# A change to a kernel

A Trainium2 kernel in raw Bass. Each change is traced through the code before it is run; then its result is given, and at the end why.

## The inputs

From the reference program:

~~~python
kernel_name = 'mk_dlrm_tower_d1_rec_r8_2623c5'
~~~

The reference program's inputs, by name, type and shape:

~~~text
dense_ctx: float32 [512, 16]
ids: int32 [512, 40]
tbl_0: float32 [125000, 64]
tbl_1: float32 [12500, 64]
tbl_2: float32 [1000, 64]
tbl_3: float32 [1000, 64]
tbl_4: float32 [1000, 64]
tbl_5: float32 [125000, 64]
tbl_6: float32 [1250, 64]
tbl_7: float32 [12500, 64]
tbl_8: float32 [1250, 64]
tbl_9: float32 [12500, 64]
tbl_10: float32 [12500, 64]
tbl_11: float32 [125000, 64]
tbl_12: float32 [1000, 64]
tbl_13: float32 [12500, 64]
tbl_14: float32 [1250, 64]
tbl_15: float32 [12500, 64]
tbl_16: float32 [1250, 64]
tbl_17: float32 [1000, 64]
tbl_18: float32 [1250, 64]
tbl_19: float32 [1250, 64]
tbl_20: float32 [1250, 64]
tbl_21: float32 [1250, 64]
tbl_22: float32 [1250, 64]
tbl_23: float32 [1250, 64]
tbl_24: float32 [1000, 64]
tbl_25: float32 [1250, 64]
tbl_26: float32 [12500, 64]
tbl_27: float32 [1000, 64]
tbl_28: float32 [1000, 64]
tbl_29: float32 [1000, 64]
tbl_30: float32 [1250, 64]
tbl_31: float32 [1250, 64]
tbl_32: float32 [1000, 64]
tbl_33: float32 [1000, 64]
tbl_34: float32 [1000, 64]
tbl_35: float32 [1000, 64]
tbl_36: float32 [1000, 64]
tbl_37: float32 [1000, 64]
tbl_38: float32 [1250, 64]
tbl_39: float32 [1250, 64]
W_top1: float32 [796, 512]
b_top1: float32 [512]
W_top2: float32 [512, 256]
b_top2: float32 [256]
W_top3: float32 [256, 1]
L0_rec_W: float32 [780, 64, 64]
~~~

## The kernel

This version passes the check below.

~~~python
from contextlib import ExitStack
import concourse.bass as bass
from concourse import mybir
F32 = mybir.dt.float32
I32 = mybir.dt.int32
I16 = mybir.dt.int16
BF16 = mybir.dt.bfloat16
ALU = mybir.AluOpType
ACT = mybir.ActivationFunctionType
ROWS = 128
BANK = 512
FIELDS = 40
DIM = 64
BATCH = 512
DENSE = 16
CHUNKS = BATCH // ROWS
UNITS = FIELDS // 2
QUAD = 32
ROUND = 4
DUO_SLOTS = 3
PROD_ROUNDS = 4
PROD_SLOTS = PROD_ROUNDS * ROUND
LAG = 2
GATHER_SLOTS = 6
W_SLOTS = 8
PAIRED = 14
QUADS = (UNITS - PAIRED) // 2
BLOCK_ROUNDS = QUAD // 4
GATHER_LEAD = 8
FOLDED = range(11, 18)
GATHERED_FIRST = 24
def pair_index(i, j):
    return i * FIELDS - i * (i + 1) // 2 + (j - i - 1)
HOT_FIELDS = [2, 3, 4, 12, 17, 24, 27, 28]
HOT_UNITS = len(HOT_FIELDS) // 2
LANES = 128
WARM_UP = 8
PARTS = 3
FIELD_ORDER = HOT_FIELDS + [f for f in range(FIELDS) if f not in HOT_FIELDS]
def fields_of(u):
    return FIELD_ORDER[2 * u], FIELD_ORDER[2 * u + 1]
class Plan:
    def __init__(self):
        pairs = []
        for u in range(PAIRED):
            pairs += [("pair", k, u) for k in range(u - u % 2)]
            if u % 4 == 3:
                pairs += self.mixed(u)
        full = len(pairs) // ROUND
        self.rounds = [pairs[i * ROUND:(i + 1) * ROUND] for i in range(full)]
        self.quad_start = []
        inside = pairs[full * ROUND:]
        for c in range(QUADS):
            u = PAIRED + 2 * c
            self.quad_start.append(len(self.rounds))
            if u % 4 == 2:
                inside += self.mixed(u + 1)
            if len(inside) == ROUND:
                self.rounds.append(inside)
                inside = []
            for k in range(0, u, 2):
                self.rounds.append([("low", k, c), ("low", k + 1, c), ("high", k, c), ("high", k + 1, c)])
        if inside:
            self.rounds.append(inside)
        assert all(len(r) == ROUND for r in self.rounds[:-1])
        self.duos = [d for r in self.rounds for d in r]
        self.blocks = -(-len(self.rounds) // BLOCK_ROUNDS)
        assert len(self.rounds) == BLOCK_ROUNDS * (self.blocks - 1) + 1 and ROUND * 4 + DENSE == QUAD
        self.gather_after = self.gather_times()
        self.added = []
        for r in range(self.quad_start[0] + 2, len(self.rounds)):
            if self.is_quad(r) and self.gather_after[-1] <= ROUND * (r + 1):
                self.added.append(r)
    def gather_times(self):
        parts = 2 * CHUNKS
        after = [0] * GATHERED_FIRST + list(range(1, parts * (UNITS - HOT_UNITS) - GATHERED_FIRST + 1))
        for u in range(HOT_UNITS + GATHERED_FIRST // parts, UNITS):
            assert after[parts * (u + 1 - HOT_UNITS) - 1] + GATHER_LEAD <= self.transposed_at(u)
        for u in range(HOT_UNITS + GATHER_SLOTS, UNITS):
            assert after[parts * (u - HOT_UNITS)] > self.transposed_at(u - GATHER_SLOTS)
        return after
    def mixed(self, u):
        return [(f"mix{n}", u - 3, u) for n in range(3)]
    def by_pe(self, u):
        return len([v for v in range(HOT_UNITS, u + 1) if v not in FOLDED])
    def is_quad(self, r):
        return self.rounds[r][0][0] == "low"
    def first_round(self, u):
        if u >= PAIRED:
            return self.quad_start[(u - PAIRED) // 2]
        return next(d for d, duo in enumerate(self.duos) if u in duo[1:]) // ROUND
    def transposed_at(self, u):
        if u <= HOT_UNITS:
            return 0
        if u >= FOLDED.start:
            gathered = 2 * CHUNKS * (u + 1 - HOT_UNITS) - GATHERED_FIRST + GATHER_LEAD
            return max(ROUND * -(-gathered // ROUND), self.transposed_at(u - 1) // ROUND * ROUND + ROUND)
        return next(d for d, duo in enumerate(self.duos) if u in duo[1:])
    def tile_pairs(self, d, half):
        kind, k, c = self.duos[d]
        if kind.startswith("mix"):
            row, columns = self.mixture(kind, k)[half]
            return tuple((fields_of(row)[half], fields_of(unit)[field], slice(0, DIM)) for unit, field in columns)
        i = fields_of(k)[half]
        if kind == "pair":
            return tuple((i, j, slice(0, DIM)) for j in fields_of(c))
        part = slice(0, DIM // 2) if kind == "low" else slice(DIM // 2, DIM)
        u = PAIRED + 2 * c
        return tuple((i, j, part) for j in fields_of(u) + fields_of(u + 1))
    def mixture(self, kind, k):
        m = k + 2
        return {
            "mix0": ((k, ((k + 1, 0), (k + 1, 1))), (m, ((m + 1, 0), (m + 1, 1)))),
            "mix1": ((m, ((m, 1), (m + 1, 1))), (k, ((k, 0), (k + 1, 0)))),
            "mix2": ((m + 1, ((m, 0), (m + 1, 1))), (k + 1, ((k, 1), (k + 1, 0)))),
        }[kind]
    def place(self, d, half):
        r, n = divmod(d, ROUND)
        row = 4 * (r % BLOCK_ROUNDS)
        if not self.is_quad(r):
            row += 2 * (n // 2)
        return r // BLOCK_ROUNDS, 2 * (n % 2) + half, row
def dlrm_tower(nc, ids, hot_ids, lane_rows, tables, w1_in, w2_in, head_in, dense_in, w_in, identity, selector, out):
    plan = Plan()
    NBLK = plan.blocks
    H1 = w1_in.shape[2]
    H2 = w2_in.shape[2]
    M1, M2 = H1 // ROWS, H2 // ROWS
    with ExitStack() as ctx:
        def sb(name, shape, dt=F32):
            return ctx.enter_context(nc.sbuf_tensor(name, shape, dt))
        def psum(name, shape):
            return ctx.enter_context(nc.psum_tensor(name, shape, F32))
        def sem(name):
            return ctx.enter_context(nc.semaphore(name))
        ids_sb = sb("ids_sb", [ROWS, CHUNKS, FIELDS], I32)
        ident = sb("ident", [ROWS, ROWS])
        select = sb("select", [ROWS, 2, 2 * QUAD])
        per_lane = lane_rows.shape[1]
        lane_rows_sb = sb("lane_rows_sb", [LANES, per_lane])
        gathered = sb("gathered", [ROWS, GATHER_SLOTS, CHUNKS, 2 * DIM])
        x = sb("x", [ROWS, UNITS, BATCH])
        x_mix = sb("x_mix", [ROWS, 4, BATCH])
        x_quad = sb("x_quad", [ROWS, 2 * QUADS, BATCH])
        x_fold = sb("x_fold", [ROWS, 2, CHUNKS, 2 * DIM])
        w = sb("w", [ROWS, W_SLOTS, ROUND, ROWS])
        prod = sb("prod", [ROWS, PROD_SLOTS, 2, BATCH])
        zT = sb("zT", [ROWS, NBLK, BATCH])
        last_z = sb("last_z", [ROWS, BATCH])
        zeros = last_z[:, :].bitcast(BF16)
        w1 = sb("w1", [ROWS, NBLK, H1])
        w2 = sb("w2", [ROWS, M1, H2])
        head = sb("head", [ROWS, M1 + M2 + M2 * QUAD])
        y_out = sb("y_out", [ROWS, BATCH // 4])
        hot = [prod[:, n // 2, n % 2, :].bitcast(BF16) for n in range(PROD_SLOTS)]
        hot += [x[:, u, :].bitcast(BF16) for u in range(HOT_UNITS, UNITS)]
        hot_tables = [prod[:, PROD_SLOTS - 1 - u, :, :] for u in range(HOT_UNITS)]
        hot_ids_sb = [prod[:, PROD_SLOTS - 1 - HOT_UNITS - u // 2, u % 2, :].bitcast(I16) for u in range(HOT_UNITS)]
        hot_rest = [x_quad[:, 2 * u:2 * u + 2, :] for u in range(QUADS)] + [zT[:, 0:2, :]]
        hot_last = [zT[:, 2 + u, :].bitcast(BF16) for u in range(HOT_UNITS)]
        assert HOT_UNITS * per_lane <= len(hot) and HOT_UNITS <= len(hot_rest) and 2 + HOT_UNITS < NBLK
        h1 = [prod[:, m // 2, m % 2, :] for m in range(M1)]
        h2 = [prod[:, M1 // 2 + m // 2, m % 2, :] for m in range(M2)]
        batch_halves = [slice(0, BATCH // 2), slice(BATCH // 2, BATCH)]
        b1, b2, w3 = head[:, 0:M1], head[:, M1:M1 + M2], head[:, M1 + M2:]
        y_ps = psum("y_ps", [ROWS, DUO_SLOTS, 2, BANK])
        z_ps = psum("z_ps", [ROWS, BANK])
        t_ps = psum("t_ps", [ROWS, BANK])
        hot_ps = [y_ps[:, 2, 0, :], y_ps[:, 2, 1, :], y_ps[:, 1, 0, :], t_ps[:, :]][4 - HOT_UNITS:]
        h1_ps = [t_ps[:, :], y_ps[:, 0, 0, :], y_ps[:, 0, 1, :], y_ps[:, 1, 0, :]]
        h2_ps = [[y_ps[:, 1, 1, :], y_ps[:, 2, 0, :]], h1_ps[0:2]]
        out_ps = y_ps[:, 2, 1, 0:BATCH // 4]
        first_ps = z_ps
        assert M1 == len(h1_ps) and M2 == len(h2_ps[0])
        ids_loaded = sem("ids_loaded")
        ident_loaded = sem("ident_loaded")
        select_loaded = sem("select_loaded")
        head_loaded = sem("head_loaded")
        w1_loaded = sem("w1_loaded")
        dense_loaded = sem("dense_loaded")
        first_half_loaded = sem("first_half_loaded")
        lane_rows_loaded = sem("lane_rows_loaded")
        hot_ids_loaded = [sem(f"hot_ids_loaded{u}") for u in range(HOT_UNITS)]
        hot_tables_loaded = [sem(f"hot_tables_loaded{u}") for u in range(HOT_UNITS)]
        zeros_ready = sem("zeros_ready")
        hot_ready = sem("hot_ready")
        rest_ready = sem("rest_ready")
        last_ready = sem("last_ready")
        hot_picked = sem("hot_picked")
        w_loaded = [sem(f"w_loaded{s}") for s in range(W_SLOTS)]
        unit_gathered = [sem(f"unit_gathered{s}") for s in range(GATHER_SLOTS)]
        unit_transposed = sem("unit_transposed")
        unit_folded = sem("unit_folded")
        x_ready = sem("x_ready")
        quad_ready = sem("quad_ready")
        mix_ready = sem("mix_ready")
        y_ready = sem("y_ready")
        prod_ready = sem("prod_ready")
        added = sem("added")
        summed = sem("summed")
        z_saved = sem("z_saved")
        last_copied = sem("last_copied")
        h1_summed = sem("h1_summed")
        h1_ready = sem("h1_ready")
        h2_summed = sem("h2_summed")
        h2_ready = sem("h2_ready")
        out_summed = sem("out_summed")
        out_ready = sem("out_ready")
        out_stored = sem("out_stored")
        block = ctx.enter_context(nc.Block())
        def upper(numbers):
            return numbers.bitcast(BF16)[:, :, 1::2]
        def copy_last(engine, m):
            for q in range(4):
                at = m * QUAD + ROUND * q
                engine.dma_start(zT[at:at + ROUND, NBLK - 1, :],
                                 last_z[q * QUAD:q * QUAD + ROUND, :]).then_inc(last_copied, 16)
        @block.sync
        def _(sp):
            for u in range(HOT_UNITS):
                sp.dma_start(hot_ids_sb[u],
                             hot_ids[u:u + 1, :].broadcast_to([LANES, 2 * BATCH])).then_inc(hot_ids_loaded[u], 16)
                if u == 0:
                    sp.wait_ge(hot_ids_loaded[0], 16)
            sp.dma_start(ident[:, :], identity).then_inc(ident_loaded, 16)
            for r in range(len(plan.rounds)):
                slot = r % W_SLOTS
                if r == 2:
                    sp.wait_ge(x_ready, 1)
                if r >= W_SLOTS:
                    sp.wait_ge(y_ready, ROUND * (r - W_SLOTS + 1))
                duos = len(plan.rounds[r])
                sp.dma_start(w[:, slot, 0:duos, :],
                             w_in[:, ROUND * r:ROUND * r + duos, :]).then_inc(w_loaded[slot], 16)
            sp.wait_ge(z_saved, NBLK)
            for m in range(M1 // 2):
                copy_last(sp, m)
            sp.wait_ge(out_ready, 1)
            sp.dma_start(out.rearrange("(q b) o -> q (b o)", q=4), y_out[0:ROWS:QUAD, :]).then_inc(out_stored, 16)
            sp.wait_ge(out_stored, 16)
        @block.gpsimd
        def _(pool):
            pool.wait_ge(ids_loaded, 16)
            def gather(g):
                u, part = divmod(g, 2 * CHUNKS)
                s, c = divmod(part, CHUNKS)
                f = fields_of(u)[s]
                slot = u % GATHER_SLOTS
                if plan.gather_after[g - first]:
                    pool.wait_ge(prod_ready, plan.gather_after[g - first])
                nc.gpsimd.indirect_dma_start(
                    gathered[:, slot, c, s * DIM:(s + 1) * DIM], None, tables[f][:, :],
                    bass.IndirectOffsetOnAxis(ap=ids_sb[:, c, f:f + 1], axis=0),
                ).then_inc(unit_gathered[slot], 16)
            first = 2 * CHUNKS * HOT_UNITS
            g = first
            for r in range(len(plan.rounds)):
                while g - first < len(plan.gather_after) and plan.gather_after[g - first] < ROUND * (r + 1):
                    gather(g)
                    g += 1
                if r in plan.added:
                    for n in range(2):
                        low = (ROUND * r + n) % PROD_SLOTS
                        high = low + 2
                        pool.wait_ge(prod_ready, ROUND * r + n + 3)
                        nc.gpsimd.tensor_tensor(prod[:, low, :, :], prod[:, low, :, :], prod[:, high, :, :],
                                                ALU.add).then_inc(added, 1)
        @block.scalar
        def _(act):
            act.dma_start(lane_rows_sb[:, :], lane_rows).then_inc(lane_rows_loaded, 16)
            act.dma_start(ids_sb[:, :, :], ids).then_inc(ids_loaded, 16)
            half = per_lane // 2 * DIM
            for s, f in enumerate(fields_of(0)):
                act.dma_start(hot_tables[0][:, s, :half], tables[f][:, :half]).then_inc(first_half_loaded, 16)
            for s, f in enumerate(fields_of(0)):
                act.dma_start(hot_tables[0][:, s, half:], tables[f][:, half:]).then_inc(hot_tables_loaded[0], 16)
            act.wait_ge(hot_ids_loaded[0], 16)
            for u in range(1, HOT_UNITS):
                for s, f in enumerate(fields_of(u)):
                    act.dma_start(hot_tables[u][:, s, :], tables[f]).then_inc(hot_tables_loaded[u], 16)
            act.dma_start(select[:, :, :], selector).then_inc(select_loaded, 16)
            act.dma_start(head[:, :], head_in).then_inc(head_loaded, 16)
            for m in range(M1):
                act.dma_start(zT[(m + 1) * QUAD - DENSE:(m + 1) * QUAD, NBLK - 1, :],
                              dense_in).then_inc(dense_loaded, 16)
            def save_x(u):
                if u < HOT_UNITS:
                    act.wait_ge(hot_picked, u + 1)
                    nc.scalar.copy(x[:, u, :], hot_ps[u]).then_inc(x_ready, 1)
                elif u not in FOLDED:
                    act.wait_ge(unit_transposed, plan.by_pe(u))
                    bank = first_ps if u == HOT_UNITS else t_ps
                    nc.scalar.copy(x[:, u, :], bank[:, :]).then_inc(x_ready, 1)
                else:
                    act.wait_ge(unit_folded, u - FOLDED.start + 1)
                    for e in range(ROWS // QUAD):
                        for b in range(ROWS // QUAD):
                            to = x[e * QUAD:(e + 1) * QUAD, u, :].rearrange("e (c b) -> e c b", c=CHUNKS)
                            last = nc.scalar.copy(to[:, :, b * QUAD:(b + 1) * QUAD],
                                                  x_fold[b * QUAD:(b + 1) * QUAD, u % 2, :, e * QUAD:(e + 1) * QUAD])
                    last.then_inc(x_ready, 1)
                if u >= PAIRED:
                    act.wait_ge(x_ready, u + 1)
                    for s in range(2):
                        for h in range(2):
                            n = 2 * (u % 2) + s
                            last = nc.scalar.copy(x_quad[n * QUAD:(n + 1) * QUAD, u - PAIRED - u % 2 + h, :],
                                                  x[s * DIM + h * QUAD:s * DIM + (h + 1) * QUAD, u, :])
                    last.then_inc(quad_ready, 1)
            def save_mixture(k):
                if k:
                    before = next(d for d, duo in enumerate(plan.duos) if duo[0] == "mix2" and duo[1] == k - 4)
                    act.wait_ge(prod_ready, before + 1)
                act.wait_ge(x_ready, k + 4)
                for n, kind in enumerate(("mix1", "mix2")):
                    for half, (_, columns) in enumerate(plan.mixture(kind, k)):
                        for side, (unit, field) in enumerate(columns):
                            copied = nc.scalar.copy(x_mix[side * DIM:(side + 1) * DIM, 2 * n + half, :],
                                                    x[field * DIM:(field + 1) * DIM, unit, :])
                copied.then_inc(mix_ready, 1)
            def save_z(b):
                act.wait_ge(summed, BLOCK_ROUNDS * (b + 1))
                nc.scalar.copy(zT[:, b, :], z_ps[:, :]).then_inc(z_saved, 1)
            for r in range(len(plan.rounds)):
                for d in range(ROUND * r, ROUND * r + len(plan.rounds[r])):
                    for u in range(UNITS):
                        if plan.transposed_at(u) == d:
                            save_x(u)
                            if u % 4 == 3:
                                save_mixture(u - 3)
                if r == 12:
                    act.dma_start(w1[:, :, :], w1_in).then_inc(w1_loaded, 16)
                    act.dma_start(w2[:, :, :], w2_in).then_inc(w1_loaded, 16)
                if (r - LAG) % BLOCK_ROUNDS == BLOCK_ROUNDS - 1 and r >= LAG:
                    save_z((r - LAG) // BLOCK_ROUNDS)
            if (len(plan.rounds) - LAG) // BLOCK_ROUNDS < NBLK - 1:
                save_z(NBLK - 2)
            act.wait_ge(summed, len(plan.rounds))
            nc.scalar.copy(last_z[:, :], z_ps[:, :]).then_inc(z_saved, 1)
            act.wait_ge(z_saved, NBLK)
            for m in range(M1 // 2, M1):
                copy_last(act, m)
            act.wait_ge(head_loaded, 16)
            for m in range(M1):
                act.wait_ge(h1_summed, m + 1)
                nc.scalar.activation(h1[m], h1_ps[m], ACT.Relu, bias=b1[:, m:m + 1]).then_inc(h1_ready, 1)
            for n, part in enumerate(batch_halves):
                for m in range(M2):
                    act.wait_ge(h2_summed, M2 * n + m + 1)
                    nc.scalar.activation(h2[m][:, part], h2_ps[n][m][:, part], ACT.Relu,
                                         bias=b2[:, m:m + 1]).then_inc(h2_ready, 1)
            act.wait_ge(out_summed, 2)
            nc.scalar.copy(y_out[:, :], out_ps).then_inc(out_ready, 1)
        @block.vector
        def _(dve):
            def one_hot(u, chunks):
                dve.wait_ge(hot_ids_loaded[u], 16)
                for q in chunks:
                    nc.vector.tensor_scalar(hot[per_lane * u + q], hot_ids_sb[u], lane_rows_sb[:, q:q + 1], None,
                                            ALU.is_equal).then_inc(hot_ready, 1)
            def split_rest(u):
                dve.wait_ge(hot_tables_loaded[u], 32)
                if u == 0:
                    dve.wait_ge(first_half_loaded, 32)
                nc.vector.tensor_tensor(hot_rest[u], hot_tables[u], upper(hot_tables[u]),
                                        ALU.subtract).then_inc(rest_ready, 1)
            def split_last(u):
                dve.wait_ge(rest_ready, u + 1)
                nc.vector.tensor_tensor(hot_last[u].rearrange("p (s n) -> p s n", s=2), hot_rest[u],
                                        upper(hot_rest[u]), ALU.subtract).then_inc(last_ready, 1)
            nc.vector.memset(zeros[:, :], 0.0).then_inc(zeros_ready, 1)
            dve.wait_ge(lane_rows_loaded, 16)
            every = list(range(per_lane))
            half = per_lane // 2
            one_hot(0, every[:half])
            split_rest(0)
            one_hot(0, every[half:])
            split_last(0)
            for u in range(1, HOT_UNITS):
                early = 3 if u == 1 else 0
                one_hot(u, every[:early])
                split_rest(u)
                one_hot(u, every[early:])
                split_last(u)
            def fold_unit(u):
                turn = (u - HOT_UNITS) // GATHER_SLOTS + 1
                dve.wait_ge(unit_gathered[u % GATHER_SLOTS], 16 * 2 * CHUNKS * turn)
                dve.wait_ge(x_ready, u - 1)
                nc.vector.transpose(x_fold[:, u % 2, :, :],
                                    gathered[:, u % GATHER_SLOTS, :, :]).then_inc(unit_folded, 1)
            have = {"x": 0, "quads": 0}
            for d, (kind, k, c) in enumerate(plan.duos):
                r = d // ROUND
                for u in FOLDED:
                    if plan.transposed_at(u) == d:
                        fold_unit(u)
                if kind in ("low", "high"):
                    if c >= have["quads"]:
                        have["quads"] = c + 1
                        dve.wait_ge(quad_ready, 2 * have["quads"])
                    n = 2 * c if kind == "low" else 2 * c + 1
                    factor = x_quad[:, n:n + 1, :].broadcast_to([ROWS, 2, BATCH])
                else:
                    if c >= have["x"]:
                        have["x"] = c + 1
                        dve.wait_ge(x_ready, have["x"])
                    if kind == "pair":
                        factor = x[:, c:c + 1, :].broadcast_to([ROWS, 2, BATCH])
                    elif kind == "mix0":
                        factor = x[:, k + 1:k + 4:2, :]
                    else:
                        dve.wait_ge(mix_ready, k // 4 + 1)
                        n = 0 if kind == "mix1" else 2
                        factor = x_mix[:, n:n + 2, :]
                dve.wait_ge(y_ready, d + 1)
                if d % ROUND == 0 and r >= PROD_ROUNDS:
                    dve.wait_ge(summed, r - PROD_ROUNDS + 1)
                nc.vector.tensor_tensor(prod[:, d % PROD_SLOTS, :, :], y_ps[:, d % DUO_SLOTS, :, :], factor,
                                        ALU.mult).then_inc(prod_ready, 1)
        @block.tensor
        def _(pe):
            def pick_rows(u, q, part):
                for s in range(2):
                    if part == PARTS - 1:
                        at = s * per_lane * DIM + q * DIM
                        weights = hot_last[u][:, at:at + DIM]
                    else:
                        weights = upper((hot_tables[u], hot_rest[u])[part])[:, s, q * DIM:(q + 1) * DIM]
                    last = nc.tensor.matmul(hot_ps[u][s * DIM:(s + 1) * DIM, :], weights,
                                            hot[per_lane * u + q][:, s * BATCH:(s + 1) * BATCH],
                                            start=q == 0 and part == 0,
                                            stop=q == per_lane - 1 and part == PARTS - 1)
                return last
            def warm_up():
                pe.wait_ge(zeros_ready, 1)
                for _ in range(WARM_UP):
                    nc.tensor.matmul(y_ps[:, 0, 0, :], zeros[:, 0:ROWS], zeros[:, 0:BANK], start=True, stop=True)
            def pick_unit(u):
                half = per_lane // 2
                for q in range(per_lane):
                    if q == 0:
                        pe.wait_ge(hot_tables_loaded[u] if u else first_half_loaded, 32)
                    pe.wait_ge(hot_ready, per_lane * u + q + 1)
                    if u == 0 and q < half:
                        pick_rows(0, q, 0)
                        continue
                    if u == 0 and q == half:
                        pe.wait_ge(hot_tables_loaded[0], 32)
                        pe.wait_ge(rest_ready, 1)
                        for before in range(half):
                            pick_rows(0, before, 1)
                    if q == 0:
                        pe.wait_ge(rest_ready, u + 1)
                    pick_rows(u, q, 0)
                    pick_rows(u, q, 1)
                if u == HOT_UNITS - 1:
                    transpose_unit(HOT_UNITS)
                pe.wait_ge(last_ready, u + 1)
                for q in range(per_lane):
                    last = pick_rows(u, q, 2)
                last.then_inc(hot_picked, 1)
            def transpose_unit(u):
                turn = (u - HOT_UNITS) // GATHER_SLOTS + 1
                if u == HOT_UNITS:
                    pe.wait_ge(ident_loaded, 16)
                pe.wait_ge(unit_gathered[u % GATHER_SLOTS], 16 * 2 * CHUNKS * turn)
                if u == HOT_UNITS:
                    bank = first_ps
                else:
                    bank = t_ps
                    pe.wait_ge(x_ready, u)
                for c in range(CHUNKS):
                    last = nc.tensor.transpose(bank[:, c * ROWS:(c + 1) * ROWS],
                                               gathered[:, u % GATHER_SLOTS, c, :], ident[:, :])
                last.then_inc(unit_transposed, 1)
            have = {"x": 0}
            def interact(d):
                kind, k, c = plan.duos[d]
                r = d // ROUND
                if d % ROUND == 0:
                    pe.wait_ge(w_loaded[r % W_SLOTS], 16 * (r // W_SLOTS + 1))
                units = [row for row, _ in plan.mixture(kind, k)] if kind.startswith("mix") else [k, k]
                need = max(units) + 1
                if d == 1:
                    need = max(need, HOT_UNITS - 1)
                if need > have["x"]:
                    pe.wait_ge(x_ready, need)
                    have["x"] = need
                if d >= DUO_SLOTS:
                    pe.wait_ge(prod_ready, d - DUO_SLOTS + 1)
                for half in range(2):
                    rows = slice(half * DIM, half * DIM + DIM)
                    last = nc.tensor.matmul(y_ps[:, d % DUO_SLOTS, half, :], w[rows, r % W_SLOTS, d % ROUND, :],
                                            x[rows, units[half], :], start=True, stop=True)
                last.then_inc(y_ready, 1)
            def sum_round(r):
                b, _, row = plan.place(ROUND * r, 0)
                quad = plan.is_quad(r)
                if row == 0 and b:
                    pe.wait_ge(z_saved, b)
                closes = row == QUAD - 4 or r == len(plan.rounds) - 1
                if r in plan.added:
                    pe.wait_ge(added, 2 * (plan.added.index(r) + 1))
                    duos = range(ROUND * r, ROUND * r + 2)
                else:
                    duos = range(ROUND * r, ROUND * r + len(plan.rounds[r]))
                    pe.wait_ge(prod_ready, duos[-1] + 1)
                for d in duos:
                    for half in range(2):
                        _, q, row = plan.place(d, half)
                        last = nc.tensor.matmul(z_ps[q * QUAD:(q + 1) * QUAD, :],
                                                select[:, 1 if quad else 0, QUAD - row:2 * QUAD - row],
                                                prod[:, d % PROD_SLOTS, half, :],
                                                start=(r % BLOCK_ROUNDS == 0 and d < ROUND * r + 2),
                                                stop=closes and d >= duos[-1] - 1)
                last.then_inc(summed, 1)
            def layer1(m, blocks, first=False, last=False):
                for b in blocks:
                    rows = slice(m * QUAD, (m + 1) * QUAD) if b == NBLK - 1 else slice(0, ROWS)
                    done = nc.tensor.matmul(h1_ps[m], w1[rows, b, m * ROWS:(m + 1) * ROWS], zT[rows, b, :],
                                            start=first and b == blocks[0], stop=last and b == blocks[-1])
                return done
            warm_up()
            for r in range(len(plan.rounds)):
                for d in range(ROUND * r, ROUND * r + len(plan.rounds[r])):
                    for u in range(UNITS):
                        if plan.transposed_at(u) == d:
                            if u < HOT_UNITS:
                                pick_unit(u)
                            elif u > HOT_UNITS and u not in FOLDED:
                                transpose_unit(u)
                    interact(d)
                if r == LAG:
                    pe.wait_ge(select_loaded, 16)
                if r >= LAG:
                    sum_round(r - LAG)
            sum_round(len(plan.rounds) - LAG)
            pe.wait_ge(w1_loaded, 32)
            full = list(range(NBLK - 1))
            layer1(0, full[:-1], first=True)
            pe.wait_ge(z_saved, NBLK - 1)
            layer1(0, full[-1:])
            for r in range(len(plan.rounds) - LAG + 1, len(plan.rounds)):
                sum_round(r)
            for m in range(1, M1 - 1):
                layer1(m, full, first=True)
            pe.wait_ge(dense_loaded, 16 * M1)
            pe.wait_ge(last_copied, 16 * 4 * M1)
            for m in range(M1 - 1):
                layer1(m, [NBLK - 1], last=True).then_inc(h1_summed, 1)
            layer1(M1 - 1, [NBLK - 1], first=True)
            layer1(M1 - 1, full, last=True).then_inc(h1_summed, 1)
            def layer2(n, m):
                for k in range(M1):
                    if n == 0 and m == 0:
                        pe.wait_ge(h1_ready, k + 1)
                    last = nc.tensor.matmul(h2_ps[n][m][:, batch_halves[n]], w2[:, k, m * ROWS:(m + 1) * ROWS],
                                            h1[k][:, batch_halves[n]], start=(k == 0), stop=(k == M1 - 1))
                last.then_inc(h2_summed, 1)
            def layer3(n):
                for k in range(M2):
                    pe.wait_ge(h2_ready, M2 * n + k + 1)
                    for q in (2 * n, 2 * n + 1):
                        last = nc.tensor.matmul(out_ps[q * QUAD:(q + 1) * QUAD, :], w3[:, k * QUAD:(k + 1) * QUAD],
                                                h2[k][:, q * ROWS:(q + 1) * ROWS],
                                                start=(k == 0), stop=(k == M2 - 1))
                last.then_inc(out_summed, 1)
            layer2(0, 0)
            layer2(0, 1)
            layer2(1, 0)
            pe.wait_ge(head_loaded, 16)
            layer3(0)
            layer2(1, 1)
            layer3(1)
def kernel(**inputs):
    import numpy as np
    import concourse.bacc as bacc
    from concourse.bass_utils import run_bass_kernel_spmd
    plan = Plan()
    identity = np.eye(ROWS, dtype=np.float32)
    selector = np.zeros((ROWS, 2, 2 * QUAD), np.float32)
    for e in range(ROWS):
        selector[e, 0, QUAD + e // DIM] = 1.0
        selector[e, 1, QUAD + e // QUAD] = 1.0
    W = np.asarray(inputs["L0_rec_W"])
    w_rows = np.zeros((ROWS, len(plan.duos), ROWS), np.float32)
    W_top1 = np.asarray(inputs["W_top1"])
    w1_rows = np.zeros((ROWS, plan.blocks, W_top1.shape[1]), np.float32)
    parts = [(m, slice(m * ROWS, (m + 1) * ROWS)) for m in range(W_top1.shape[1] // ROWS)]
    for d in range(len(plan.duos)):
        for half in range(2):
            b, q, row = plan.place(d, half)
            for side, pair in enumerate(plan.tile_pairs(d, half)):
                i, j, part = pair
                p = pair_index(min(i, j), max(i, j))
                n = part.stop - part.start
                w_rows[half * DIM:(half + 1) * DIM, d, side * n:(side + 1) * n] = (W[p] if i < j else W[p].T)[:, part]
                if b < plan.blocks - 1:
                    w1_rows[q * QUAD + row + side, b] = W_top1[p]
                else:
                    for m, columns in parts:
                        w1_rows[m * QUAD + ROUND * q + row + side, b, columns] = W_top1[p, columns]
    pairs = FIELDS * (FIELDS - 1) // 2
    for m, columns in parts:
        w1_rows[(m + 1) * QUAD - DENSE:(m + 1) * QUAD, plan.blocks - 1, columns] = W_top1[pairs:, columns]
    def by_rows(a):
        a = np.asarray(a)
        return a.reshape(-1, ROWS, a.shape[-1] if a.ndim > 1 else 1).transpose(1, 0, 2)
    w2_rows = by_rows(inputs["W_top2"])
    w3_rows = np.zeros((ROWS, w2_rows.shape[2] // ROWS, QUAD), np.float32)
    w3_rows[:, :, 0] = by_rows(inputs["W_top3"])[:, :, 0]
    head = np.concatenate([by_rows(inputs[n])[:, :, 0] for n in ("b_top1", "b_top2")]
                          + [w3_rows.reshape(ROWS, -1)], axis=1)
    nc = bacc.Bacc("TRN2", target_bir_lowering=False, num_devices=1)
    arrays = {}
    def given(name, array):
        array = np.ascontiguousarray(array)
        arrays[name] = array
        return nc.dram_tensor(name, array.shape, mybir.dt.from_np(array.dtype), kind="ExternalInput").ap()
    hot_rows = inputs[f"tbl_{HOT_FIELDS[0]}"].shape[0]
    per_lane = -(-hot_rows // LANES)
    lane_rows = np.arange(LANES * per_lane, dtype=np.float32).reshape(LANES, -1)
    hot_ids = np.ascontiguousarray(np.asarray(inputs["ids"])[:, HOT_FIELDS].T).view(np.int16)[:, ::2]
    hot_ids = hot_ids.reshape(HOT_UNITS, 2 * BATCH)
    assert LANES * per_lane < 2 ** 15
    def table(f):
        rows = np.asarray(inputs[f"tbl_{f}"])
        if f in HOT_FIELDS:
            rows = np.concatenate([rows, np.zeros((LANES * per_lane - len(rows), DIM), np.float32)])
            rows = rows.reshape(LANES, per_lane * DIM)
        return given(f"in_tbl_{f}", rows)
    tables = [table(f) for f in range(FIELDS)]
    ids = given("ids_rows", np.asarray(inputs["ids"]).reshape(CHUNKS, ROWS, FIELDS).transpose(1, 0, 2))
    out = nc.dram_tensor("out_0", (BATCH, 1), F32, kind="ExternalOutput").ap()
    dlrm_tower(nc, ids, given("hot_ids", hot_ids), given("lane_rows", lane_rows), tables, given("w1_rows", w1_rows), given("w2_rows", w2_rows), given("head_rows", head),
               given("dense_rows", np.asarray(inputs["dense_ctx"]).T), given("w_rows", w_rows),
               given("identity", identity), given("selector", selector), out)
    r = run_bass_kernel_spmd(nc, [arrays], core_ids=[0])
    return r.results[0]["out_0"]
~~~

## The check

Each version is built for the chip and then run in the instruction-level simulator with its race detector on. The run must end, and the outputs must be finite and agree with the reference within bounds. A version can fail by a data race, a semaphore race, a deadlock, NaN or inf, wrong values, a read of memory that it has not written, or a refusal by the build. The simulator fills memory that was never written with NaN and refuses most reads of bytes that still belong to an earlier tile.

## Change 1, to the kernel above

~~~diff
--- before.py
+++ after.py
@@ -21,6 +21,7 @@
 PROD_ROUNDS = 4
 PROD_SLOTS = PROD_ROUNDS * ROUND
 LAG = 2
+PHASE = 3
 GATHER_SLOTS = 6
 W_SLOTS = 8
 PAIRED = 14
@@ -71,6 +72,20 @@
         for r in range(self.quad_start[0] + 2, len(self.rounds)):
             if self.is_quad(r) and self.gather_after[-1] <= ROUND * (r + 1):
                 self.added.append(r)
+        self.phased = ROUND * (self.added[0] + LAG)
+        assert self.phased % PHASE == 0
+        self.sums = self.sum_times()
+    def sum_times(self):
+        times = {}
+        done = 0
+        for d in range(PHASE - 1, self.phased, PHASE):
+            ready = max(done, (d + 1 - LAG * ROUND + PHASE - 2) // 2) if d + PHASE < self.phased else 2 * self.added[0]
+            ready = max(done, min(ready, 2 * self.added[0]))
+            times[d] = [divmod(h, 2) for h in range(done, ready)]
+            done = ready
+        for r in range(self.added[0], len(self.rounds) - LAG):
+            times[ROUND * (r + LAG) + ROUND - 1] = [(r, 0)] if r in self.added else [(r, 0), (r, 1)]
+        return times
     def gather_times(self):
         parts = 2 * CHUNKS
         after = [0] * GATHERED_FIRST + list(range(1, parts * (UNITS - HOT_UNITS) - GATHERED_FIRST + 1))
@@ -85,6 +100,9 @@
         return len([v for v in range(HOT_UNITS, u + 1) if v not in FOLDED])
     def is_quad(self, r):
         return self.rounds[r][0][0] == "low"
+    def ends_block(self, half_round):
+        r, n = half_round
+        return r % BLOCK_ROUNDS == BLOCK_ROUNDS - 1 and (n == 1 or r in self.added)
     def first_round(self, u):
         if u >= PAIRED:
             return self.quad_start[(u - PAIRED) // 2]
@@ -319,7 +337,7 @@
                                                     x[field * DIM:(field + 1) * DIM, unit, :])
                 copied.then_inc(mix_ready, 1)
             def save_z(b):
-                act.wait_ge(summed, BLOCK_ROUNDS * (b + 1))
+                act.wait_ge(summed, 2 * BLOCK_ROUNDS * (b + 1))
                 nc.scalar.copy(zT[:, b, :], z_ps[:, :]).then_inc(z_saved, 1)
             for r in range(len(plan.rounds)):
                 for d in range(ROUND * r, ROUND * r + len(plan.rounds[r])):
@@ -328,14 +346,14 @@
                             save_x(u)
                             if u % 4 == 3:
                                 save_mixture(u - 3)
+                    for half_round in plan.sums.get(d, []):
+                        if plan.ends_block(half_round):
+                            save_z(half_round[0] // BLOCK_ROUNDS)
                 if r == 12:
                     act.dma_start(w1[:, :, :], w1_in).then_inc(w1_loaded, 16)
                     act.dma_start(w2[:, :, :], w2_in).then_inc(w1_loaded, 16)
-                if (r - LAG) % BLOCK_ROUNDS == BLOCK_ROUNDS - 1 and r >= LAG:
-                    save_z((r - LAG) // BLOCK_ROUNDS)
-            if (len(plan.rounds) - LAG) // BLOCK_ROUNDS < NBLK - 1:
-                save_z(NBLK - 2)
-            act.wait_ge(summed, len(plan.rounds))
+            save_z(NBLK - 2)
+            act.wait_ge(summed, 2 * len(plan.rounds))
             nc.scalar.copy(last_z[:, :], z_ps[:, :]).then_inc(z_saved, 1)
             act.wait_ge(z_saved, NBLK)
             for m in range(M1 // 2, M1):
@@ -414,7 +432,7 @@
                         factor = x_mix[:, n:n + 2, :]
                 dve.wait_ge(y_ready, d + 1)
                 if d % ROUND == 0 and r >= PROD_ROUNDS:
-                    dve.wait_ge(summed, r - PROD_ROUNDS + 1)
+                    dve.wait_ge(summed, 2 * (r - PROD_ROUNDS + 1))
                 nc.vector.tensor_tensor(prod[:, d % PROD_SLOTS, :, :], y_ps[:, d % DUO_SLOTS, :, :], factor,
                                         ALU.mult).then_inc(prod_ready, 1)
         @block.tensor
@@ -493,27 +511,27 @@
                     last = nc.tensor.matmul(y_ps[:, d % DUO_SLOTS, half, :], w[rows, r % W_SLOTS, d % ROUND, :],
                                             x[rows, units[half], :], start=True, stop=True)
                 last.then_inc(y_ready, 1)
-            def sum_round(r):
+            def sum_half(r, n):
                 b, _, row = plan.place(ROUND * r, 0)
                 quad = plan.is_quad(r)
-                if row == 0 and b:
+                if row == 0 and b and n == 0:
                     pe.wait_ge(z_saved, b)
-                closes = row == QUAD - 4 or r == len(plan.rounds) - 1
-                if r in plan.added:
+                whole = r in plan.added
+                if whole:
                     pe.wait_ge(added, 2 * (plan.added.index(r) + 1))
-                    duos = range(ROUND * r, ROUND * r + 2)
-                else:
-                    duos = range(ROUND * r, ROUND * r + len(plan.rounds[r]))
+                first = ROUND * r + 2 * n
+                duos = range(first, min(first + 2, len(plan.duos)))
+                if not whole:
                     pe.wait_ge(prod_ready, duos[-1] + 1)
+                ends = plan.ends_block((r, n)) or duos[-1] == len(plan.duos) - 1
                 for d in duos:
                     for half in range(2):
                         _, q, row = plan.place(d, half)
                         last = nc.tensor.matmul(z_ps[q * QUAD:(q + 1) * QUAD, :],
                                                 select[:, 1 if quad else 0, QUAD - row:2 * QUAD - row],
                                                 prod[:, d % PROD_SLOTS, half, :],
-                                                start=(r % BLOCK_ROUNDS == 0 and d < ROUND * r + 2),
-                                                stop=closes and d >= duos[-1] - 1)
-                last.then_inc(summed, 1)
+                                                start=r % BLOCK_ROUNDS == 0 and n == 0, stop=ends)
+                last.then_inc(summed, 2 if whole else 1)
             def layer1(m, blocks, first=False, last=False):
                 for b in blocks:
                     rows = slice(m * QUAD, (m + 1) * QUAD) if b == NBLK - 1 else slice(0, ROWS)
@@ -530,18 +548,18 @@
                             elif u > HOT_UNITS and u not in FOLDED:
                                 transpose_unit(u)
                     interact(d)
-                if r == LAG:
-                    pe.wait_ge(select_loaded, 16)
-                if r >= LAG:
-                    sum_round(r - LAG)
-            sum_round(len(plan.rounds) - LAG)
+                    if d == min(plan.sums):
+                        pe.wait_ge(select_loaded, 16)
+                    for half_round in plan.sums.get(d, []):
+                        sum_half(*half_round)
+            sum_half(len(plan.rounds) - LAG, 0)
             pe.wait_ge(w1_loaded, 32)
             full = list(range(NBLK - 1))
             layer1(0, full[:-1], first=True)
             pe.wait_ge(z_saved, NBLK - 1)
             layer1(0, full[-1:])
-            for r in range(len(plan.rounds) - LAG + 1, len(plan.rounds)):
-                sum_round(r)
+            for n in range(2):
+                sum_half(len(plan.rounds) - 1, n)
             for m in range(1, M1 - 1):
                 layer1(m, full, first=True)
             pe.wait_ge(dense_loaded, 16 * M1)
~~~

### Trace

**Step 1. Hunks in order.**
- New constant `PHASE = 3`.
- `Plan.__init__` gains `self.phased`, an assert on it, and `self.sums`. `sum_times()` maps a duo index d to a list of half rounds (r, n).
- `ends_block` says which half round closes a z block.
- `save_z` now waits `summed` in half rounds, `2 * BLOCK_ROUNDS * (b + 1)`.
- The scalar loop calls `save_z` by `plan.sums`. `save_z(NBLK - 2)` becomes unconditional, and the last wait becomes `2 * len(plan.rounds)`.
- The vector wait for prod slot reuse is doubled to `2 * (r - PROD_ROUNDS + 1)`.
- `sum_round` becomes `sum_half`. It touches z_ps, `select`, prod, `added`, `prod_ready` and `z_saved`, and increments `summed` by 1 or 2.
- The tensor loop issues sums from `plan.sums.get(d, [])`. The `select_loaded` wait moves, and the tail calls `sum_half(len(plan.rounds) - LAG, 0)` and both halves of the last round.

**Step 2. Plan numbers.** For u = 0..13 the pairs number 2·(0+2+4+6+8+10+12) = 84. Mixes at u = 3, 7, 11 add 9, giving 93, so full = 23 and one duo is left in `inside`.
- c=0, u=14: 14 % 4 = 2, so three mixes are added. `inside` reaches 4 and becomes round 23. Quad rounds 24..30 follow (7).
- c=1, u=16: no mixes. Rounds 31..38 (8).
- c=2, u=18: three mixes go into an empty `inside`, which holds 3 and is not flushed. Rounds 39..47 (9).
- `if inside:` appends round 48 with 3 duos.

That is 49 rounds, 7 blocks, and 48·4 + 3 = 195 duos. The duos hold 4 field pairs each on average, and 195·4 = 780 = 40·39/2, which confirms the count. The assert 49 == 8·6 + 1 holds. The valid d are 0..194.

**Step 3. `added` and `phased`.** `gather_after` has 24 zeros, then 1..104, so its last value is 104. `added` starts at r = quad_start[0] + 2 = 25, where 104 <= 4·26 holds. Rounds 25..47 are all quads, so `added` is 25..47; round 48 starts with a mix and is excluded. `phased` = 4·27 = 108, divisible by 3, so the assert passes.

**Step 4. First part of `sum_times`.** The expression is (d + 1 − 8 + 1)//2 = (d − 6)//2.
- d=2 and d=5: empty lists.
- d=8: ready 1, so [(0,0)].
- d=11: ready 2, so [(0,1)].
- d=14: ready 4, so [(1,0), (1,1)].
- d=104: ready 49.
- d=107: forced to 50, so [(24,1)].

Halves 0..49 are each issued once and cover rounds 0..24. The highest duo consumed at d is 2·ready − 1 <= d − 7, whose y the tensor engine has already issued.

**Step 5. Does the earlier `select_loaded` wait block?** `min(plan.sums)` is 2, so it is met after interact(2). The scalar queue issues that load after waiting only on `hot_ids_loaded[0]`, which comes from a sync DMA. Nothing there depends on the tensor engine.

**Step 6. Does prod slot reuse stall?** At d = 4r the vector engine waits `summed` >= 2(r − 3). The tensor engine can run through interact(4r + 2) before it needs that product. In the phased part, some d in 4r..4r+2 has ready >= 2r − 3, which exceeds 2r − 6. In the later part, round r − 4 is issued at d = 4(r − 2) + 3, earlier than 4r. For r = 28 the need is 50, reached at d = 107. This wait is met.

**Step 7. z_ps flags and blocks.** `start` is set for duos 4r and 4r + 1 of a block's first round. `2 * (n % 2) + half` gives q = 0..3 once each, so each quadrant's bits are cleared once. The `z_saved` wait stands before half 0 of that round. Blocks 0..4 end at rounds 7, 15, 23 (n = 1) and 31, 39 (whole), all inside `plan.sums`. The scalar engine's saves at d follow only work that the tensor engine issued at or before d.

**Step 8. Second part of `sum_times`.** `for r in range(self.added[0], len(self.rounds) - LAG)` is r = 25..46. The key is `ROUND * (r + LAG) + ROUND - 1`.
- r=25: key 111, [(25,0)].
- r=45: key 4·47 + 3 = 191, [(45,0)].
- r=46: key 4·48 + 3 = 195, [(46,0)].

Is d = 195 ever visited? The tensor loop runs `for d in range(ROUND * r, ROUND * r + len(plan.rounds[r]))`; for r = 48 that is 192, 193, 194. `plan.sums.get(195, [])` is never asked for. The removed code summed round 46 through `if r >= LAG: sum_round(r - LAG)` at r = 48, regardless of how many duos that round had.

**Step 9. Does the tail supply round 46?** The tail calls `sum_half(len(plan.rounds) - LAG, 0)`, which is (47, 0), and later `sum_half(len(plan.rounds) - 1, n)`, which is (48, 0) and (48, 1). Round 46 is issued nowhere.

**Step 10. Values of `summed`.** Rounds 0..24 give 50. Rounds 25..45 are 21 whole rounds at 2 each, giving 92. After the loop, (47, 0) waits `added` >= 46. The pool engine adds all 23 rounds without waiting on `summed`, and the last products need only round 44 summed (90), so this wait is met and `summed` becomes 94.

The tensor engine then does `pe.wait_ge(w1_loaded, 32)`, layer 1 over blocks 0..4, and `pe.wait_ge(z_saved, NBLK - 1)`, which is 6. Blocks 0..4 give 5 saves. The sixth is `save_z(NBLK - 2)` = save_z(5), which waits `summed` >= 2·8·6 = 96. The value stays at 94, because the only remaining increments, from round 48, stand behind the `z_saved` wait on the same tensor queue. The scalar and tensor engines wait on each other for ever.

**Step 11. Other places.** `sum_half(48, 1)` clips duos to 194, so it stays in range. The operand shapes and partitions of the z matmuls are unchanged. Even past that wait, the total would be 96 against the final wait for 98.

**Step 12. Weighing.** No earlier fault turned up in the phased part. The lost key 195 follows from fixed counts and holds on every schedule. The forecast is a hang near the end, with the tensor engine at `z_saved` >= 6 and the scalar engine at `summed` >= 96, before any output is stored.

Verdict before the run: it deadlocks (chance of passing: 2 in 100).

### Result

The version failed with a data race.

~~~text
PsumBankConflict: PSUM bank conflict (core 0): PE WRITE(z_ps) and the earlier Activation READ(z_ps) both use PSUM bank 6, partitions 0-31, and nothing orders them: the earlier instruction is Activation instruction #31 and engine PE is only synchronized with Activation instructions through #30.
Prior Instruction I-783 : ACT TensorCopy wait:S[unit_transposed]>=1 out=[dt.float32@x_set+2048:[[10240, 128], [1, 512]]] in=[dt.float32@z_ps_set:[[512, 128], [1, 512]]]  update:S[x_ready]++1
Current Instruction I-1863 :  PE Matmult wait:S[prod_ready]>=2 out=[dt.float32@z_ps_set:[[512, 32], [1, 512]]] in=[dt.float32@prod_set:[[16384, 128], [1, 512]], dt.float32@select_set+32:[[128, 128], [1, 32]]] start_tensor_calc=True stop_tensor_calc=False tile_size=(128, 32) tile_position=(0, 0) 
~~~

## Trying a fix

I-783 is `save_x(4)`: it reads z_ps because `first_ps = z_ps`. I-1863 is the first matmul of `sum_half(0, 0)`, behind `prod_ready` >= 2; PE is ordered only through Activation #30, the read is #31. The old first sum followed interact(11), and `transpose_unit(5)` at d=11 waits `x_ready` >= 5. The line `times[d] = ...` moves it to d=8, where interact has needed only `x_ready` >= 4 and product 5. The first sum can itself wait for that save, wherever the schedule puts it. Steps 8 to 10 found a second fault, hidden here: key 195 is never visited, so round 46 is lost. Clamping the key to the last duo restores its old place for both users of `plan.sums`.

~~~diff
--- before.py
+++ after.py
@@ -85,5 +85,6 @@
             done = ready
         for r in range(self.added[0], len(self.rounds) - LAG):
-            times[ROUND * (r + LAG) + ROUND - 1] = [(r, 0)] if r in self.added else [(r, 0), (r, 1)]
+            last = min(ROUND * (r + LAG) + ROUND - 1, len(self.duos) - 1)
+            times[last] = [(r, 0)] if r in self.added else [(r, 0), (r, 1)]
         return times
     def gather_times(self):
@@ -515,4 +516,6 @@
                 b, _, row = plan.place(ROUND * r, 0)
                 quad = plan.is_quad(r)
+                if r == 0 and n == 0:
+                    pe.wait_ge(x_ready, HOT_UNITS + 1)
                 if row == 0 and b and n == 0:
                     pe.wait_ge(z_saved, b)
~~~

The fifth `x_ready` increment is the z_ps copy itself, issued at d=0 after a transpose that precedes interact(0), so the wait cannot block; later increments follow on the same queue. Key 194 is free, since round 45 uses 191. `summed` then reaches 94 after the loop, 96 after round 47 and 98 at the end, matching both final waits. The remaining risk is another ordering that the earlier sums lost, but other z_ps reuse is guarded by `z_saved`. Chance of passing: 91 in 100.

The patched version stopped with an error in the simulator.

~~~text
RuntimeError: Attempt to read from psum tensor z_ps but that data is in the middle of an accumulation group. 
~~~

### A second try, on top of the first

The first try's bank conflict no longer shows; another fault that it hid does. The message names z_ps, but no instruction or partitions. From the code, the read is likely the last one, `nc.scalar.copy(last_z[:, :], z_ps[:, :])`. Round 48 has duos 192 to 194: by `2 * (n % 2) + half`, 192 and 194 write quadrants 0 and 1, 193 alone writes 2 and 3. The removed flag `closes and d >= duos[-1] - 1` stopped at 193 and 194. The change's `ends` tests `duos[-1] == len(plan.duos) - 1` per half round, true only for 194, so quadrants 2 and 3 are started and never stopped. The stop must be judged per duo: 193 and 194, but not 192, whose quadrants 194 still accumulates into. Ends of earlier blocks have two duos and stop all four quadrants.

~~~diff
--- before.py
+++ after.py
@@ -527,5 +527,5 @@
                 if not whole:
                     pe.wait_ge(prod_ready, duos[-1] + 1)
-                ends = plan.ends_block((r, n)) or duos[-1] == len(plan.duos) - 1
+                ends = plan.ends_block((r, n))
                 for d in duos:
                     for half in range(2):
@@ -534,5 +534,6 @@
                                                 select[:, 1 if quad else 0, QUAD - row:2 * QUAD - row],
                                                 prod[:, d % PROD_SLOTS, half, :],
-                                                start=r % BLOCK_ROUNDS == 0 and n == 0, stop=ends)
+                                                start=r % BLOCK_ROUNDS == 0 and n == 0,
+                                                stop=ends or d + 2 >= len(plan.duos))
                 last.then_inc(summed, 2 if whole else 1)
             def layer1(m, blocks, first=False, last=False):
~~~

With 195 duos, `d + 2 >= len(plan.duos)` holds for 193 and 194 only, so every quadrant gets its stop exactly once in the last block, on the same matmuls as in the original. Blocks 0 to 5 keep `ends_block`, which marks half 1 of rounds 7, 15, 23 and the whole rounds 31, 39, 47. No wait or increment changes. What remains is a fault in the tail that no run has reached, which the unchanged waits there make unlikely. Chance of passing: 93 in 100.

The patched version passed the check.

The patched version passed the simulator check and was not run on a chip. It cures the race: the first sum now waits for unit 4's copy. All it gives up is that sum running ahead of the copy; half-round sums stay. The key clamp was tested only together with the other hunks, so the predicted hang was never seen. The pass bears out the "likely" reading of the unnamed z_ps read.

## Why change 1 failed

The deciding rule, from the first message and the Trainium skill's PSUM page, is that two engines may not use one bank and quadrant unordered. Besides `transpose_unit(5)`, the old place after d=11 was covered by `interact(11)`: it waits `prod_ready` >= 9, and product 7 needs `x_ready` >= 5. For round 0 `b` is 0, so the `z_saved` wait is skipped. A chip is exposed too: an overlap raises `PSUM_COLLISION` and can corrupt data, and `start` could overwrite uncopied values (not run).

The second run adds the simulator's rule, as the message puts it, against reading data in the middle of an accumulation group: here the group in each quadrant had to be closed by `stop` before its data is read. That fault concerns the check: by the same page, the `last_mm` flag has no observable effect on trn2 and a synchronised read inside a group is allowed.

The trace in hindsight. Step 7 went wrong: "The `z_saved` wait stands before half 0 of that round." For round 0, `if row == 0 and b and n == 0:` is false, so no wait stands there. The step treated z_ps as holding only sums. `first_ps = z_ps` and `bank = first_ps if u == HOT_UNITS else t_ps` show an earlier tenant, and comparing d=8 with the old position after d=11 would have shown the lost order. Step 12's "No earlier fault turned up in the phased part" falls with it.

Step 7 also checked `start` and left out `stop`. Comparing the old per-duo test with the new `ends` for the three duos of round 48 would have shown the open quadrants.

Steps 8 to 10 hold on recount. That hang was not run, because the race is met first, and the patched version lacks it: its key for round 46 is 194.

To carry over. When a change moves the first write to a PSUM bank earlier in an engine's queue, list every alias of that bank and check that the write is still ordered after the previous tenant's last access by another engine, whether by a wait of its own or by one made for other work. When it also splits an accumulation, recount `start` and `stop` for each quadrant, the short last round included.
